# A change to a kernel

A Trainium2 kernel in Tile. Each change is traced through the code before it is run; then its result is given, and at the end why.

## The inputs

From the reference program:

~~~python
kernel_name = 'mk_decoder_preln_d2_seqx_r4_004f61'
~~~

The reference program's inputs, by name, type and shape:

~~~text
x: float32 [32, 100, 256]
ctx_768: float32 [32, 361, 192]
mask_BxS2_bk0: bool [32, 361]
mask_1x1xSxS2_bk0: bool [1, 1, 100, 361]
L0_attn_w_qkv: float32 [256, 768]
L0_attn_w_proj: float32 [256, 256]
L0_xattn_ln_x_g: float32 [192]
L0_xattn_ln_x_b: float32 [192]
L0_xattn_ln_l_g: float32 [256]
L0_xattn_ln_l_b: float32 [256]
L0_xattn_qn_g: float32 [64]
L0_xattn_kn_g: float32 [64]
L0_xattn_Wq: float32 [256, 256]
L0_xattn_Wkv: float32 [512, 192]
L0_xattn_Wlkv: float32 [512, 256]
L0_xattn_Wo: float32 [256, 256]
L0_xattn_bo: float32 [256]
L0_ffn_in_proj_w: float32 [768, 256]
L0_ffn_in_proj_b: float32 [768]
L0_ffn_out_proj_w: float32 [256, 256]
L0_ffn_out_proj_b: float32 [256]
L0_ffn_gate_w: float32 [8, 256]
L0_ffn_gate_b: float32 [8]
L0_ffn_expert_w: float32 [8, 256, 256]
L0_ffn_expert_b: float32 [8, 256]
L0_ffn_ln1_w: float32 [256]
L0_ffn_ln1_b: float32 [256]
L0_ffn_ln2_w: float32 [256]
L0_ffn_ln2_b: float32 [256]
L1_attn_wq: float32 [256, 256]
L1_attn_bq: float32 [256]
L1_attn_wk: float32 [256, 256]
L1_attn_bk: float32 [256]
L1_attn_wv: float32 [256, 256]
L1_attn_bv: float32 [256]
L1_attn_wo: float32 [256, 256]
L1_attn_bo: float32 [256]
L1_attn_w1: float32 [16, 256]
L1_attn_b1: float32 [256]
L1_attn_w2: float32 [256, 16]
L1_attn_b2: float32 [16]
L1_attn_hadamard: float32 [8, 8]
L1_attn_rot: float32 [16, 8, 3]
L1_xattn_ln_gamma: float32 [256]
L1_xattn_ln_beta: float32 [256]
L1_xattn_Wq: float32 [256, 1024]
L1_xattn_Wkv: float32 [192, 2048]
L1_xattn_Wo: float32 [1024, 256]
L1_xattn_bo: float32 [256]
L1_ffn_shared_w1: float32 [1024, 256]
L1_ffn_shared_w2: float32 [256, 1024]
L1_ffn_experts_w1: float32 [8, 1024, 256]
L1_ffn_experts_w2: float32 [8, 256, 1024]
L1_ffn_gate_w: float32 [8, 256]
~~~

## The kernel

This version passes the check below. Parts that the changes do not touch are left out, as marked.

~~~python
from contextlib import ExitStack
import numpy as np
import concourse.bass as bass
import concourse.tile as tile
from concourse import mybir
from concourse.masks import make_identity
from concourse._compat import with_exitstack
F32 = mybir.dt.float32
U8 = mybir.dt.uint8
U32 = mybir.dt.uint32
I32 = mybir.dt.int32
AF = mybir.ActivationFunctionType
ALU = mybir.AluOpType
AX = mybir.AxisListType
P = 128
B, T, D = 32, 100, 256
S2, DC = 361, 192
G = 4
NG = B // G
GT = G * T
H = 16
XH = 4
E = 8
HID = 1024
NTOK = B * T
NCH = NTOK // 128
TILES = (2 * NTOK + E * 127) // 128
ROW = D + E + 1
# ... lines 29 to 43 left out
    at, out = 0, {}
# ... lines 45 to 51 left out
def kernel_body(ctx: ExitStack, tc: tile.TileContext, io: dict, out: bass.AP):
# ... lines 53 to 87 left out
    def bc(ap, axis, n):
        ap = ap.unsqueeze(axis)
        shape = list(ap.shape)
        shape[axis] = n
        return ap.to_broadcast(shape)
# ... lines 93 to 99 left out
    def evac_affine(dst, src, scale=None, bias=None):
# ... lines 101 to 106 left out
        elif scale is None:
            nc.vector.tensor_scalar(dst, src, bias, None, ALU.add)
        elif bias is None:
# ... lines 110 to 177 left out
    xrows = [xpool.tile([T, G, ROW], F32, tag=f"x{g}", name=f"x{g}") for g in range(NG)]
# ... lines 179 to 182 left out
    def open_weights(n, bufs=1):
# ... lines 184 to 204 left out
    for g in range(1, NG):
        load_x(g)
    def heads_attention(pool, w, wo, bias, norm, turn, res, fill):
        qTs, kTs, vas, sms, exs, eTs, backs, oTs, turned_ = {}, {}, {}, {}, {}, {}, {}, {}, {}
        def queries_or_keys(g, m):
# ... lines 210 to 218 left out
            if m < 2:
                for e, keep in enumerate((col("even"), col("odd"))):
# ... lines 221 to 225 left out
                    elif e == 0:
# ... lines 227 to 229 left out
            elif bias is None:
# ... lines 231 to 263 left out
            tok = slice(i * T, (i + 1) * T)
            both = [sc_tile() for _ in range(2)]
            for j in range(4):
                for r in range(4):
                    p0, c, e = 32 * r, j // 2, j % 2
                    nc.tensor.matmul(
                        both[r // 2][:T, r % 2, j * T : (j + 1) * T],
                        qTs[g][p0 : p0 + 32, e, c, tok], kTs[g][p0 : p0 + 32, c, tok],
                        start=True, stop=True,
                    )
            return both
        def masked(s, hf, ps):
            sm = pool.tile([T, 8, T], F32, tag="s", name="s", bufs=3)
            nc.vector.tensor_tensor(
                sm.rearrange("p (r j) k -> p r j k", r=2),
                ps[:T, :, :GT].rearrange("p r (j k) -> p r j k", k=T),
                bc(bc(causal, 1, 4), 1, 2), ALU.add,
            )
            sms[s, hf] = sm
        def lowered(s, hf):
            sm = sms[s, hf]
            nmx = small.tile([T, 8], F32, tag="nmx", name="nmx")
            nc.vector.tensor_reduce(nmx, sm, AX.X, ALU.max, negate=True)
            nc.gpsimd.tensor_tensor(sm, sm, bc(nmx, 2, T), ALU.add)
        def exponentials(s, hf):
            ex = pool.tile([T, 8, T], F32, tag="ex", name="ex", bufs=4)
            nc.scalar.activation(ex, sms.pop((s, hf)), AF.Exp, scale=0.25)
            exs[s, hf] = ex
        def turn_weights(s):
            for r in range(4):
                pt = mm_tile()
                for j in range(4):
                    nc.tensor.transpose(
                        pt[:T, j * T : (j + 1) * T], exs[s, r // 2][:, 4 * (r % 2) + j, :],
                        ident[:T, :T],
                    )
                eT = pool.tile([T, 4, T], F32, tag="eT", name="eT", bufs=5)
                nc.scalar.copy(eT.rearrange("p j q -> p (j q)"), pt[:T, :GT])
                eTs[s, r] = eT
            exs.pop((s, 0)), exs.pop((s, 1))
        def sums(s):
            po = mm_tile()
            for r in range(4):
                for j in range(4):
                    h0 = (8 * (j // 2) + 2 * r + j % 2) * 17
                    nc.tensor.matmul(
                        po[32 * j : 32 * j + 32, r * T : (r + 1) * T], vas[s][:, h0 : h0 + 32],
                        eTs[s, r][:, j, :], start=True, stop=True, tile_position=(0, 32 * j),
                    )
            back = pool.tile([P, GT], F32, tag="back", name="back")
            nc.scalar.copy(back, po[:, :GT])
            backs[s] = back
            vas.pop(s)
        def divided(s):
            pt = mm_tile()
            for r in range(4):
                nc.tensor.transpose(
                    pt[:T, r * P : (r + 1) * P], backs[s][:, r * T : (r + 1) * T], ident
                )
            p3 = pt[:T, :].rearrange("p (h d) -> p h d", d=32)
            rc = small.tile([T, H], F32, tag="rc", name="rc")
            nc.vector.reciprocal(rc, p3[:, :, 16])
            o = pool.tile([T, H, 16], F32, tag="o", name="o")
            nc.vector.tensor_tensor(o, p3[:, :, 0:16], bc(rc, 2, 16), ALU.mult)
            backs[s] = o
        def turn_sums(s):
            pt = mm_tile()
            for c in range(2):
                nc.tensor.transpose(
                    pt[:, c * T : (c + 1) * T],
                    backs[s][:, 8 * c : 8 * c + 8, :].rearrange("p h d -> p (h d)"),
                    ident[:T, :T],
                )
            oT = pool.tile([P, 2, T], F32, tag="oT", name="oT")
            nc.scalar.copy(oT.rearrange("p c t -> p (c t)"), pt[:, : 2 * T])
            oTs[s] = oT
            backs.pop(s)
        def output(s):
            oT = oTs.pop(s)
            ps = mm_tile()
# ... lines 344 to 350 stand in the diff
                queries_or_keys(0, m)
            values(0)
            ps = scores(0)
            for hf in range(2):
# ... lines 355 to 361 stand in the diff
                more = s + 1 < B
                if more:
                    ps = scores(s + 1)
                    masked(s + 1, 0, ps[0])
                if g < NG:
                    if i == 0:
                        turned_[g] = turn(g)
                    for m in ((0,), (1,), (2, 3), ())[i]:
                        queries_or_keys(g, m)
                if i >= 1 and g + 1 < NG:
                    norm(g + 1, i - 1)
                fill(s, 0)
                if 1 <= s <= B:
                    divided(s - 1)
# ... lines 376 to 381 stand in the diff
                if more:
                    lowered(s + 1, 1)
                    values(s + 1)
                if 1 <= s <= B:
                    turn_sums(s - 1)
                if more:
                    exponentials(s + 1, 0)
                if s < B:
                    sums(s)
                fill(s, 2)
                if 1 <= s <= B:
                    output(s - 1)
                if more:
                    exponentials(s + 1, 1)
                fill(s, 3)
    w1 = open_weights(1)
    x0_wa = w1.tile([P, 512], F32, name="x0_wa")
    nc.sync.dma_start(x0_wa, io["x0_wkv"][0:P])
    x0_wb = w1.tile([P, 512], F32, name="x0_wb")
    for e in range(2):
        nc.sync.dma_start(x0_wb[64 * e : 64 * e + 64], io["x0_wkv"][P:DC])
    x0_wl = weight(w1, "x0_wl", D, 768)
    x0_wo = weight(w1, "x0_wo", D, D)
    with tc.tile_pool(name="a0", bufs=2) as pool:
        xns = {}
        def norm(g, part):
            if part == 1:
                xns[g] = stats(xs[g], G, tag="n")
            elif part == 2:
                xn = pool.tile([T, G, D], F32, tag="xn", name="xn")
                centered(xn, xs[g], G, xns[g])
                xns[g] = xn
        def turn_group(g):
            xT = pool.tile([P, 2, GT], F32, tag="xT", name="xT", bufs=3)
            transposed(xT, xns.pop(g), tiles=mm_tile)
            return xT, xT
        def res(s, ps):
            xi = xs[s // G][:, s % G, :]
            nc.vector.tensor_tensor(xi, xi, ps, ALU.add)
        def fill(s, part):
            pass
        fill.steps = 0
        heads_attention(pool, a0_w, a0_wo, None, norm, turn_group, res, fill)
    close_weights(0)
    w2 = open_weights(2)
    f0_w = weight(w2, "f0_w", D, 768)
    f0_wo = weight(w2, "f0_wo", D, D)
    f0_wg = weight(w2, "f0_wg", D, P)
    f0_we = weight(w2, "f0_we", D, E * D)
    f0_eb = plain(w2, "f0_eb", [E, D])
    rope = plain(w2, "rope", [P, 3, T])
    kch = CCH + [(S2, T)]
    NK = S2 + T
    with tc.tile_pool(name="x0", bufs=2) as pool, tc.tile_pool(name="x0p", bufs=1) as fixed:
        cbuf, kbuf, mbuf = [], [], []
        for n in range(2):
            cb = fixed.tile([P, 3, DC], F32, tag=f"cb{n}", name=f"cb{n}")
            nc.gpsimd.memset(cb[96:128, 2, :], 0.0)
            cbuf.append(cb)
            mb = fixed.tile([T, NK], F32, tag=f"mb{n}", name=f"mb{n}")
            nc.gpsimd.memset(mb[:, S2:], 0.0)
            mbuf.append(mb)
        for n in range(3):
            kb = fixed.tile([P, 5, D], F32, tag=f"kb{n}", name=f"kb{n}")
            nc.gpsimd.memset(kb[96:128, 2:5, :], 0.0)
            kbuf.append(kb)
        gains = fixed.tile([P, 1], F32, name="gains")
        nc.vector.tensor_scalar(gains, col("x0_qg"), col("x0_kg"), -0.125, ALU.mult, ALU.mult)
        def latents(g, part):
            if part < 2:
                lns[g] = stats(xs[g], G, twice=True, tag="l", half=part, got=lns.get(g))
            else:
                ln = pool.tile([T, G, D], F32, tag="ln", name="ln", bufs=1)
                centered(ln, xs[g], G, lns[g])
                lns[g] = ln
        def latents_turned(ln):
            lnT = pool.tile([P, 2, GT], F32, tag="lnT", name="lnT")
            transposed(lnT, ln, "x0_lg", "x0_lb", tiles=mm_tile)
            return lnT
        cbs, cns, cTs, kbs, kns, vbs, kTs, exs, eTs, oTs = {}, {}, {}, {}, {}, {}, {}, {}, {}, {}
# ... lines 462 to 558 left out
        def keys_normed(b):
# ... lines 560 to 563 left out
            nc.gpsimd.tensor_tensor(
                kn_.rearrange("p k (h d) -> p (k h) d", d=64),
                kbs.pop(b).rearrange("p k (h d) -> p (k h) d", d=64), bc(rn, 2, 64), ALU.mult,
# ... lines 567 to 632 left out
        def divided(b, c):
# ... lines 634 to 637 left out
            nc.gpsimd.tensor_tensor(ex[:, two], ex[:, two], bc(rc, 2, NK), ALU.mult)
# ... lines 639 to 679 left out
        def at(b, f, *args):
            if 0 <= b < B:
                f(b, *args)
        with in_order():
# ... lines 684 to 688 left out
            latents(0, 1)
            latents(0, 2)
            context_normed(1, 0)
            lnTs[0] = latents_turned(lns.pop(0))
            for n in range(-4, B + 1):
                at(n + 6, context)
                at(n + 2, mask, 0)
                at(n + 2, squares)
                at(n + 1, keys_turned, 0)
                at(n, divided, 1)
                at(n + 1, keys_turned, 1)
                at(n - 1, output)
                at(n + 2, roots)
                at(n + 3, own_keys_values)
                for k in range(4):
                    at(n, turn_weights, k)
                at(n + 5, context_normed, 1)
                if 0 <= n + 4 < B:
                    context_turned(n + 4, 0)()
                g = (n + 4) // G + 1
                if (n + 4) % G == 3 and g < NG:
                    lnTs[g] = latents_turned(lns.pop(g))
                g = (n + 5) // G
                if (n + 5) % G >= 1 and g + 1 < NG:
                    latents(g + 1, (n + 5) % G - 1)
                at(n + 6, context_normed, 0)
                at(n + 2, keys_normed)
                at(n + 2, mask, 1)
                at(n + 3, keys_values, 0)
                at(n + 3, keys_values, 1)
                for c in range(2):
                    at(n + 1, scores, c)
                at(n, sums)
                out_ = context_turned(n + 4, 1) if 0 <= n + 4 < B else None
                at(n + 1, exponentials, 0)
                at(n, sums_out)
                at(n + 1, exponentials, 1)
                if out_:
                    out_()
                at(n + 1, divided, 0)
    def top2(pool, val, n, iota8, np_=T):
        top = small.tile([P, G, 8], F32, tag="top", name="top")
        idx = small.tile([P, G, 8], U32, tag="idx", name="idx")
        idf = small.tile([P, G, 2], F32, tag="idf", name="idf")
        hot = small.tile([P, 2, G, 8], F32, tag="hot", name="hot")
        for i in range(n):
            nc.vector.max(top[:np_, i, :], val[:, i, :])
            nc.vector.max_index(idx[:np_, i, :], top[:np_, i, :], val[:, i, :])
        nc.vector.tensor_copy(idf[:np_, :n, :], idx[:np_, :n, 0:2])
        for k in range(2):
            nc.vector.tensor_tensor(
                hot[:np_, k, :n, :], bc(iota8[:np_], 1, n),
                idf[:np_, :n, k : k + 1].to_broadcast([np_, n, 8]), ALU.is_equal,
            )
        return top, hot
    close_weights(1)
    w3 = open_weights(3)
    a1_w = weight(w3, "a1_w", D, 768)
    a1_wo = weight(w3, "a1_wo", D, D)
    a1_w1 = w3.tile([P, 2, D], F32, name="a1_w1")
    nc.gpsimd.memset(a1_w1, 0.0)
    for r in range(4):
        for e in range(2):
            p0 = 32 * r + 16 * e
            nc.sync.dma_start(a1_w1[p0 : p0 + 16, e, :], io["a1_w1"])
    a1_w2t = plain(w3, "a1_w2t", [16, D])
    a1_b2 = plain(w3, "a1_b2", [16, 1])
    a1_had = plain(w3, "a1_had", [16, 16])
    a1_hadT = plain(w3, "a1_hadT", [16, P])
    a1_rot = plain(w3, "a1_rot", [P, 16])
    a1_im = plain(w3, "a1_im", [P, P])
    a1_sum = plain(w3, "a1_sum", [P, 4, 32])
    a1_sel = plain(w3, "a1_sel", [P, 2, 32])
    with tc.tile_pool(name="f0", bufs=2) as pool:
        xls = {}
        xrTs, xlTs = {}, {}
        def norm(g, part):
            if part == 0:
                xls[g] = stats(xs[g], G, tag="n", shift=True)
            elif part == 1:
# ... lines 769 to 775 stand in the diff
                    ps = mm_tile()
                    for i in range(G):
                        nc.tensor.transpose(
# ... lines 779 to 796 stand in the diff
            xi = xls[s // G][:, s % G, :]
            nc.vector.tensor_tensor(xi, xi, ps, ALU.add)
        x1s, x1Ts, wts, accs = {}, {}, {}, {}
        parts = {}
        wt_dram = dram.tile([NG, E * GT], F32, name="wt_dram")
        def rows_of(g, part):
            xl = xls[g]
            if part == 0:
                nc.gpsimd.tensor_tensor(xl, xl, bc(row("f0_bo"), 1, G), ALU.add)
            elif part == 1:
                parts[g] = stats(xl, G, tag="r", shift=True)
            else:
                x1 = pool.tile([T, G, D], F32, tag="x1", name="x1")
                scaled(x1, xl, G, parts[g])
                x1s[g] = x1
                xls.pop(g)
        def gating(g, part):
            if part == 0:
                x1T = pool.tile([P, 2, GT], F32, tag="x1T", name="x1T")
                transposed(x1T, x1s.pop(g), "f0_ln1w", "f0_ln1b", tiles=mm_tile)
                pg = mm_tile()
                project(
                    pg[:, :GT], [f0_wg[:, c, :] for c in range(2)],
                    [x1T[:, c, :] for c in range(2)],
                )
                lgT = small.tile([E, GT], F32, tag="wtT", name="lgT", bufs=2)
                nc.scalar.activation(lgT, pg[:E, :GT], AF.Identity, bias=col("f0_gb", 0, E))
                x1Ts[g], parts[g] = x1T, lgT
                return
            if part == 1:
                lgT = parts[g]
                pg = mm_tile()
                for i in range(G):
                    nc.tensor.transpose(
                        pg[:T, i * E : (i + 1) * E], lgT[:, i * T : (i + 1) * T], ident[:E, :E]
                    )
                lg = small.tile([T, G, E], F32, tag="lg", name="lg")
                p3 = pg[:T, : G * E].rearrange("p (g e) -> p g e", e=E)
                nmx = small.tile([T, G], F32, tag="nmg", name="nmg")
                nc.vector.tensor_reduce(nmx, p3, AX.X, ALU.max, negate=True)
                nc.vector.tensor_tensor(lg, p3, bc(nmx, 2, E), ALU.add)
                nc.scalar.activation(lg, lg, AF.Exp)
                parts[g] = lg
                return
            lg = parts.pop(g)
            sm = small.tile([T, G], F32, tag="smg", name="smg")
            nc.vector.tensor_reduce(sm, lg, AX.X, ALU.add)
            nc.vector.reciprocal(sm, sm)
            gt = small.tile([T, G, E], F32, tag="gt", name="gt")
            nc.vector.tensor_tensor(gt, lg, bc(sm, 2, E), ALU.mult)
            _, hot = top2(pool, gt, G, row("iota", P))
            wt = small.tile([T, G, E], F32, tag="wt", name="wt")
            nc.vector.tensor_tensor(wt, hot[:T, 0], hot[:T, 1], ALU.add)
            nc.vector.tensor_tensor(wt, wt, gt, ALU.mult)
            wts[g] = [wt]
        def gates_turned(g):
            wt = wts[g][0]
            pw = mm_tile()
            for i in range(G):
                nc.tensor.matmul(
                    pw[:E, i * T : (i + 1) * T], wt[:, i, :], ident[:T, :T],
                    start=True, stop=True,
                )
            wtT = small.tile([E, GT], F32, tag="wtT", name="wtT", bufs=2)
            evac(wtT, pw[:E, :GT])
            nc.sync.dma_start(wt_dram[g].rearrange("(e t) -> e t", e=E), wtT)
            wts[g] = wtT
        wbs, xgs = {}, {}
        def gate(n):
            if n < E * NG:
                g, e = n // E, n % E
                wb = pool.tile([P, GT], F32, tag="wb", name="wb", bufs=3)
                nc.sync.dma_start(
                    wb, wt_dram[g : g + 1, e * GT : (e + 1) * GT].to_broadcast([P, GT])
                )
# ... lines 872 to 878 stand in the diff
            ps = mm_tile()
            at = slice(m * P, (m + 1) * P)
            if i == 0:
                nc.tensor.matmul(ps[:, :GT], f0_eb[:, at], wts[g], start=True, stop=False)
                if m == 0:
                    accs[g] = pool.tile([P, 2, GT], F32, tag="acc", name="acc", bufs=1)
            for e in range(2 * i, 2 * i + 2):
                for k in range(2):
                    nc.tensor.matmul(
                        ps[:, :GT], f0_we[:, k, e * D + m * P : e * D + (m + 1) * P],
                        xgs[E * g + e][:, k, :], start=(i > 0 and e == 2 * i and k == 0),
                        stop=(e == 2 * i + 1 and k == 1),
                    )
            acc = accs[g][:, m, :]
            nc.vector.tensor_tensor(
                acc, ps[:, :GT], x1Ts[g][:, m, :] if i == 0 else acc, ALU.add
            )
            if m == 1:
                xgs.pop(E * g + 2 * i), xgs.pop(E * g + 2 * i + 1)
        def end(g, part):
            if part == 0:
                yo = pool.tile([T, G, D], F32, tag="x1", name="yo")
                acc = accs.pop(g)
                x1Ts.pop(g)
                for i2 in range(2):
                    pt = mm_tile()
                    for i in range(2):
                        for c in range(2):
                            tok = slice((2 * i2 + i) * T, (2 * i2 + i + 1) * T)
                            nc.tensor.transpose(
                                pt[:T, i * D + c * P : i * D + (c + 1) * P], acc[:, c, tok], ident
                            )
                    nc.scalar.copy(
                        yo[:, 2 * i2 : 2 * i2 + 2, :].rearrange("p g d -> p (g d)"), pt[:T, :]
                    )
                x1s[g, "end"] = yo
            elif part == 1:
                parts[g, "end"] = stats(x1s[g, "end"], G, tag="e", shift=True)
            else:
                yo = x1s.pop((g, "end"))
                scaled(yo, yo, G, parts.pop((g, "end")))
                nc.gpsimd.tensor_tensor(yo, yo, bc(row("f0_ln2w"), 1, G), ALU.mult)
                nc.gpsimd.tensor_tensor(yo, yo, bc(row("f0_ln2b"), 1, G), ALU.add)
# ... lines 922 to 947 stand in the diff
        )
    close_weights(2)
    w4 = open_weights(4)
    x1_wq = weight(w4, "x1_wq", D, 1024)
    x1_wa = w4.tile([P, 2048], F32, name="x1_wa")
    nc.sync.dma_start(x1_wa, io["x1_wkv"][0:P])
    x1_wbk = w4.tile([P, 4, P], F32, name="x1_wbk")
    x1_wbv = w4.tile([P, 1024], F32, name="x1_wbv")
    for e in range(2):
        half = slice(64 * e, 64 * e + 64)
        nc.sync.dma_start(
            x1_wbk[half],
            io["x1_wkv"][P:DC, 0:1024].rearrange("p (m e n) -> e p m n", e=2, n=P)[e],
        )
        nc.sync.dma_start(x1_wbv[half], io["x1_wkv"][P:DC, 1024:2048])
    x1_wo = weight(w4, "x1_wo", 1024, D)
    share_psum(sc=3, mm=2)
    with tc.tile_pool(name="a1", bufs=2) as pool, tc.tile_pool(name="a1p", bufs=1) as fixed:
        cs = fixed.tile([P, 2, 16], F32, name="cs")
        for k, shift in enumerate((np.pi / 2, 0.0)):
            a = fixed.tile([P, 16], F32, tag=f"ang{k}", name=f"ang{k}")
            t = fixed.tile([P, 16], F32, tag=f"turns{k}", name=f"turns{k}")
            nc.vector.tensor_scalar(a, a1_rot, 0.5, float(shift), ALU.mult, ALU.add)
            nc.vector.tensor_scalar(
                t, a, float(1 / (2 * np.pi)), 12582912.0, ALU.mult, ALU.add
            )
            nc.vector.tensor_scalar(
                t, t, 12582912.0, float(-2 * np.pi), ALU.subtract, ALU.mult
            )
            nc.vector.tensor_tensor(a, a, t, ALU.add)
            nc.vector.tensor_scalar(a, a, 3.1415925, -3.1415925, ALU.min, ALU.max)
            nc.scalar.activation(cs[:, k], a, AF.Sin)
        w2h = fixed.tile([P, 2, 32], F32, name="w2h")
        nc.gpsimd.memset(w2h, 0.0)
        for c in range(2):
            ps = mm_tile()
            nc.tensor.matmul(
                ps[:, :16], a1_w2t[:, c * P : (c + 1) * P], a1_had, start=True, stop=True
            )
            evac(w2h[:, c, 0:16], ps[:, :16])
        ps = mm_tile()
        nc.tensor.matmul(ps[:, :1], a1_hadT, a1_b2, start=True, stop=True)
        b2h = fixed.tile([P, 1], F32, name="b2h")
        nc.vector.tensor_copy(b2h, ps[:, :1])
        xns, xTs, qks, vms, mos = {}, {}, {}, {}, {}
        def project_group(g, part):
            if part == 0:
                xns[g] = stats(xs[g], G, tag="n")
            elif part == 1:
                xn = pool.tile([T, G, D], F32, tag="xn", name="xn", bufs=1)
                centered(xn, xs[g], G, xns[g])
                xns[g] = xn
            elif part < 4:
                c = part - 2
                if c == 0:
                    xTs[g] = pool.tile([P, 2, GT], F32, tag="xT", name="xT")
                ps = mm_tile()
                for i in range(G):
                    nc.tensor.transpose(
                        ps[:, i * T : (i + 1) * T], xns[g][:, i, c * P : (c + 1) * P],
                        ident[:T, :T],
                    )
                nc.vector.tensor_copy(xTs[g][:, c, :], ps[:, :GT])
            elif part < 8:
                m = part - 4
                if m == 0:
                    qks[g] = pool.tile([P, 2, 2, GT], F32, tag="qk", name="qk")
                ps = mm_tile()
                project(
                    ps[:, :GT], [a1_w[:, k, m * P : (m + 1) * P] for k in range(2)],
                    [xTs[g][:, k, :] for k in range(2)],
                )
                nc.vector.tensor_scalar(
                    qks[g][:, m // 2, m % 2, :], ps[:, :GT],
                    col(("a1_bq", "a1_bk")[m // 2], m % 2), None, ALU.add,
                )
            elif part == 8:
                xm = pool.tile([P, 2, G], F32, tag="xm", name="xm")
                nc.vector.tensor_reduce(
                    xm, xTs[g].rearrange("p c (i t) -> p c i t", t=T), AX.X, ALU.add
                )
                vms[g] = xm
            elif part == 9:
# ... lines 1031 to 1045 left out
                nc.gpsimd.tensor_tensor(own, bc(vm, 3, 32), bc(a1_sel, 2, G), ALU.mult)
# ... lines 1047 to 1057 left out
        def first(g, m, i):
# ... lines 1059 to 1125 left out
        def attend(g, part):
# ... lines 1127 to 1157 left out
            if part == 2:
                nc.gpsimd.tensor_tensor(xs[g], xs[g], bc(row("a1_bo"), 1, G), ALU.add)
# ... lines 1160 to 1172 left out
        with in_order():
            for part in range(11):
                project_group(0, part)
            for n in range(16 * NG + 12):
                g, at = n // 16, n % 16
                if n >= 4 and n - 4 < 16 * NG:
                    second((n - 4) // 16, (n - 4) % 16 // 4, n % 4)
                if g < NG:
                    first(g, at // 4, n % 4)
                for back, f, *args in around[at]:
                    if 0 <= g + back < NG and not (f is rotated and (g + back, *args) not in ys):
# ... lines 1184 to 1200 left out
    pos = w5.tile([T, 2, B], U32, name="pos1")
    base = w5.tile([P, E], F32, name="base1")
    nc.vector.tensor_scalar(base, row("iota", P), float(RG), None, ALU.mult)
    before = w5.tile([T, 2, P], F32, name="before")
# ... lines 1205 to 1209 left out
    gated = {}
    def gating(pool, g, part):
        own = slice(g * G, (g + 1) * G)
        if part == 0:
            gated[g] = stats(xs[g], G, tag="n")
        elif part == 1:
            centered(xs[g], xs[g], G, gated[g])
# ... lines 1217 to 1219 left out
        elif part == 2:
            gT = pool.tile([P, 2, GT], F32, tag="lnT", name="gT", bufs=1)
            transposed(gT, xs[g], tiles=mm_tile)
            gated[g] = gT
        elif part == 3:
            pg = mm_tile()
            for i in range(G):
                project(
                    pg[:T, i * E : (i + 1) * E],
                    [gated[g][:, c, i * T : (i + 1) * T] for c in range(2)],
# ... lines 1230 to 1249 left out
            gated[g] = df, hots, hs, hc, hh
        elif part == 4:
            df, hots, hs, hc, hh = gated[g]
# ... lines 1253 to 1257 left out
            gates = xrows[g][:, :, D : D + E]
            nc.vector.tensor_tensor(gates, hots[:T, 0], bc(g0, 2, E), ALU.mult)
            nc.vector.tensor_tensor(hots[:T, 1], hots[:T, 1], bc(g1, 2, E), ALU.mult)
            nc.vector.tensor_tensor(gates, gates, hots[:T, 1], ALU.add)
        else:
            df, hots, hs, hc, hh = gated.pop(g)
# ... lines 1264 to 1276 left out
            at = w5.tile([T, G, E], F32, tag="at", name="at", bufs=2)
            nc.vector.tensor_tensor(
                at, pl[:T, :n].rearrange("p (i e) -> p i e", e=E), bc(base[:T], 1, G), ALU.add
# ... lines 1280 to 1292 left out
    with tc.tile_pool(name="x1", bufs=2) as pool, tc.tile_pool(name="x1p", bufs=1) as fixed:
# ... lines 1294 to 1306 left out
        some = fixed.tile([T, 2], F32, name="some")
# ... lines 1308 to 1410 left out
        def divided(u):
# ... lines 1412 to 1414 left out
            nc.gpsimd.tensor_tensor(ex, ex, bc(rc, 2, S2), ALU.mult)
# ... lines 1416 to 1489 left out
        NU = 4 * B
        qTs, kTs, vbs, exs, oTs, held, lns, lowered = {}, {}, {}, {}, {}, {}, {}, {}
        def part_of(n):
# ... lines 1493 to 1495 left out
            if g > 0 and 5 <= at < 9:
                gating(pool, g - 1, at - 3)
            if g + 1 < NG:
# ... lines 1499 to 1504 left out
        def norms_of(n):
            g, at = n // 16, n % 16
            if g > 0 and at in (3, 4):
                gating(pool, g - 1, at - 3)
            if g + 1 < NG and at in (5, 6):
                normed(g + 1, at - 5)
        def turn_of(n):
            if n >= 0:
                if n % 4 == 0 and n // 4 + 2 < B:
# ... lines 1514 to 1548 left out
        with in_order():
# ... lines 1550 to 1559 left out
            for part in range(3):
                finish(NG - 1, part)
# ... lines 1562 to 1598 left out
    def get(t):
        xg = blocks.tile([P, ROW], F32, tag="xg", name="xg", bufs=6)
        at = nc.sync.value_load(rows_at[0:1, t : t + 1], min_val=0, max_val=E * RG)
        load = nc.sync.dma_start(xg, sorted_dram[bass.ds(at, P), :])
# ... lines 1603 to 1610 left out
        xgs[t] = xg
    with tc.tile_pool(name="f1s", bufs=2, side="right") as pool, in_order(SP):
        xns_, xTs_, hTs, accs, held = {}, {}, {}, {}, {}
# ... lines 1614 to 1675 left out
        def blocks_of():
# ... lines 1677 to 1680 left out
            first = pool.tile([P, E], F32, tag="first", name="first", bufs=1)
            nc.vector.tensor_scalar(first, iota8, float(RG), None, ALU.mult)
            nc.vector.tensor_tensor(nb, base, first, ALU.subtract)
# ... lines 1684 to 1689 left out
            nc.vector.scalar_tensor_tensor(first, nb, -128.0, first, ALU.mult, ALU.add)
            le = pool.tile([P, TILES, E], F32, tag="le", name="le", bufs=1)
            nc.vector.tensor_tensor(le, bc(iota_f, 2, E), bc(end, 1, TILES), ALU.is_ge)
# ... lines 1693 to 1698 left out
            nc.vector.tensor_tensor(
                onehot, bc(iota8, 1, TILES), bc(ef, 2, E), ALU.is_equal
            )
            nc.vector.tensor_tensor(le, onehot, bc(first, 1, TILES), ALU.mult)
# ... lines 1703 to 1717 left out
        gating(pool, NG - 1, 0)
# ... lines 1719 to 1721 left out
        gating(pool, NG - 1, 1)
# ... lines 1723 to 1725 left out
        for n in range(len(units) + 2):
# ... lines 1727 to 1739 left out
            if n in (4, 8, 12, 14):
                gating(pool, NG - 1, {4: 2, 8: 3, 12: 4, 14: 5}[n])
            if n == 18:
                blocks_of()
            if n >= 16 and n % 2 == 0 and n < 32:
                nc.gpsimd.tensor_copy(pace, hTs[units[n]][0:1, 0:1])
                for k in range(2):
                    b = B - G + (n - 16) // 2
# ... lines 1748 to 1773 left out
    with tc.tile_pool(name="f1u", bufs=2, side="right") as pool, in_order(SP):
# ... lines 1775 to 1785 left out
        def first(t):
# ... lines 1787 to 1799 left out
        def second(t):
            e, hT, xg = experts_.pop(t), hgTs.pop(t), xgs.pop(t)
# ... lines 1802 to 1808 left out
            nc.vector.tensor_tensor(ge, xg[:, D : D + E], onehot[:, t, :], ALU.mult)
# ... lines 1810 to 1812 left out
            nc.gpsimd.indirect_dma_start(
                acc_dram[:, :],
                bass.IndirectOffsetOnAxis(
                    ap=xg[:, D + E : ROW].bitcast(U32), axis=0
# ... lines 1817 to 1819 left out
        for t in range(-2, TILES):
# ... lines 1821 to 1826 left out
            if 0 <= t + 1 < TILES:
                first(t + 1)
# ... lines 1829 to 1847 left out
def _layout(a):
# ... lines 1849 to 1854 left out
    rope = np.stack([cos[:, 0::2].T, sin[:, 0::2].T, sin[:, 1::2].T], axis=1).astype(f)
# ... lines 1856 to 1894 left out
    return {
# ... lines 1896 to 1900 left out
        "causal": causal, "rope": rope, "a1_sel": sel,
# ... lines 1902 to 1923 left out
def kernel(**inputs):
# ... lines 1925 to 1938 left out
    return r.results[0]["out_x"].reshape(B, T, D)
~~~

## The check

Each version is built for the chip and then run in the instruction-level simulator with its race detector on. The run must end, and the outputs must be finite and agree with the reference within bounds. A version can fail by a data race, a semaphore race, a deadlock, NaN or inf, wrong values, a read of memory that it has not written, or a refusal by the build. The simulator fills memory that was never written with NaN and refuses most reads of bytes that still belong to an earlier tile. Tile gives a tile its slot at its first write; tiles of one tag take their slots in the order in which the code first writes them, while other ready work may be reordered; a deadlock over slots is found when the kernel is built.

## Change 1, to the kernel above

~~~diff
--- before.py
+++ after.py
@@ -344,7 +344,7 @@
             project(ps[:T, :D], [oT[:, k, :] for k in range(2)], [wo[:, k, :] for k in range(2)])
             res(s, ps[:T, :D])
         with in_order():
-            for part in range(3):
+            for part in range(4):
                 norm(0, part)
             turned_[0] = turn(0)
             for m in range(4):
@@ -355,7 +355,7 @@
                 masked(0, hf, ps[hf])
                 lowered(0, hf)
                 exponentials(0, hf)
-            for part in range(3):
+            for part in range(4):
                 norm(1, part)
             for s in range(B + 1 + fill.steps):
                 g, i = s // G + 1, s % G
@@ -376,6 +376,8 @@
                 if more:
                     lowered(s + 1, 0)
                     masked(s + 1, 1, ps[1])
+                if i == 3 and g + 1 < NG:
+                    norm(g + 1, 3)
                 if s < B:
                     turn_weights(s)
                 fill(s, 1)
@@ -769,7 +771,7 @@
                 xl = pool.tile([T, G, D], F32, tag="xl", name="xl", bufs=3)
                 scaled(xl, xs[g], G, xls[g])
                 xls[g] = xl
-            else:
+            elif part == 2:
                 xl2 = xls[g].rearrange("p g (d two) -> p g d two", two=2)
                 xlT = xlTs[g] = pool.tile([P, 2, GT], F32, tag="xlT", name="xlT")
                 for c in range(2):
@@ -779,18 +781,19 @@
                             ps[:, i * T : (i + 1) * T], xl2[:, i, :, c], ident[:T, :T]
                         )
                     nc.scalar.copy(xlT[:, c, :], ps[:, :GT])
+            if part == 3:
+                xlT = xlTs[g]
                 xrT = xrTs[g] = pool.tile([P, 2, GT], F32, tag="xrT", name="xrT")
                 xwT = pool.tile([P, 2, GT], F32, tag="xwT", name="xwT", bufs=1)
                 l4, r4, w4 = (
                     x.rearrange("p c (i t) -> p c i t", t=T) for x in (xlT, xrT, xwT)
                 )
-                first = nc.vector if g < 2 else nc.gpsimd
-                first.tensor_tensor(r4, l4, bc(bc(rope[:, 0], 1, G), 1, 2), ALU.mult)
+                nc.vector.tensor_tensor(r4, l4, bc(bc(rope[:, 0], 1, G), 1, 2), ALU.mult)
                 for c in range(2):
-                    nc.gpsimd.tensor_tensor(
+                    nc.vector.tensor_tensor(
                         w4[:, c], l4[:, 1 - c], bc(rope[:, 1 + c], 1, G), ALU.mult
                     )
-                nc.gpsimd.tensor_tensor(xrT, xrT, xwT, ALU.add)
+                nc.vector.tensor_tensor(xrT, xrT, xwT, ALU.add)
         def turn_group(g):
             return xrTs.pop(g), xlTs.pop(g)
         def res(s, ps):
@@ -872,7 +875,8 @@
                 wbs[n] = wb
         def gated(n):
             if n < E * NG:
-                xg = pool.tile([P, 2, GT], F32, tag="xg", name="xg")
+                tag = "xg" if n < 2 * (B - 2 * G) else ("xg", "xlT", "xrT")[n // 2 % 3]
+                xg = pool.tile([P, 2, GT], F32, tag=tag, name="xg")
                 nc.vector.tensor_tensor(xg, x1Ts[n // E], bc(wbs.pop(n), 1, 2), ALU.mult)
                 xgs[n] = xg
         def experts(g, i, m):
@@ -922,26 +926,33 @@
                 nc.gpsimd.tensor_tensor(xs[g], xs[g], yo, ALU.add)
         def fill(s, part):
             g, i = s // G, s % G
+            n = 2 * (s - 2 * G - 1)
+            if part % 3 == 0:
+                upto = n + part // 3 + 1
+                if s >= B:
+                    upto += 2
+                if s < B + G:
+                    upto = min(upto, E * (NG - 1) - 1)
+                while done[0] <= min(upto, E * NG - 1):
+                    gated(done[0])
+                    if done[0] % E != 5:
+                        gate(done[0] + 3)
+                    done[0] += 1
             if 1 <= g <= NG:
                 for at, f, *args in (
                     (3, rows_of, 0), (4, rows_of, 1), (6, rows_of, 2), (9, gating, 0),
-                    (10, gating, 1), (12, gating, 2), (14, gates_turned),
+                    (10, gating, 1), (11, gating, 2), (14, gates_turned),
                 ):
                     if 4 * i + part == at:
                         f(g - 1, *args)
                         if at == 14:
-                            for n in range(3 if g == 1 else 1):
-                                gate(E * (g - 1) + n)
+                            for k in range(3 if g == 1 else 1):
+                                gate(E * (g - 1) + k)
             if 3 <= g and i == 1 and part in (0, 1, 3):
                 end(g - 3, part)
-            n = 2 * (s - 2 * G - 1)
             if part in (1, 2) and 0 <= n < E * NG:
                 experts(n // E, n % E // 2, part - 1)
-            n += part // 3 + 1
-            if part % 3 == 0 and 0 <= n < E * NG:
-                gated(n)
-                if n % E != 5:
-                    gate(n + 3)
+        done = [0]
         fill.steps = 2 * G + 1
         heads_attention(
             pool, f0_w, f0_wo, ("f0_bq", "f0_bk", "f0_bv"), norm, turn_group, res, fill
~~~

### Trace

1. Hunks in order.
 - `range(3)` becomes `range(4)` for `norm(0, part)` and `norm(1, part)`.
 - `norm(g + 1, 3)` is added at `i == 3`, before `turn_weights(s)`.
 - f0's `norm` is split: part 2 fills `xlT`, part 3 fills `xrT` and `xwT`; the rope products move to the Vector engine.
 - `gated` picks its tag from `xg`, `xlT`, `xrT` when n >= 48.
 - `fill` moves gating to its front and drives it with a counter `done[0]`, two further ahead from s = 32, capped at 55 until s = 36.
 - `gating` part 2 moves from slot 12 to slot 11; a loop variable becomes `k`; `done = [0]` is new.

2. Does `norm(…, 3)` break the a0 user? Its `norm` tests `part == 1` and `elif part == 2` only, so part 3 does nothing there, and a0's `fill` is `pass`. That closes it for a0.

3. f0's part 3 reads `xlTs[g]`. For g = 0 and 1 the prologue runs part 2 and then part 3. For later groups, `norm(g + 1, i - 1)` at i = 3 runs part 2 near the top of the step, and the new call follows in the same step. `turn(g)` pops both at the next i = 0. The name is written before every read.

4. Are the Vector operands legal? `r4`, `l4`, `w4` and `rope` are all SBUF tiles starting at partition 0, with 128 partitions. Two SBUF inputs therefore start in the same quadrant, so the hang the Trainium skill describes for unequal start quadrants does not apply.

5. Moving `gating` part 2 to slot 11 puts it at i = 2, part 3. Part 1 at slot 10 has already set `parts[g] = lg`, and `gates_turned` at slot 14 follows. The order of producers and consumers holds. `done` is bound before `heads_attention` is called.

6. The `done` loop on its first trips, with n = 2(s − 9). At s = 8, part 3, upto = −2 + 2 = 0: `gated(0)`, then `gate(3)`. At s = 9, part 0, upto = 1: `gated(1)`; experts use xg 0 and 1 in parts 1 and 2; part 3 has upto = 2: `gated(2)`. This matches the old schedule. Tag `xg` has the pool's 2 slots: `gated(2)` takes the slot of 0 after both experts calls that read 0.

7. A middle trip: s = 31, n = 44. Part 3 gives upto = 46, so done = 47 afterwards. Tiles 45 and 46 then hold the two `xg` slots, and 45's last reader, `experts` at s = 31 part 2, is already issued.

8. Step s = 32: n = 46, part 0. upto = 46 + 1, then `if s >= B: upto += 2` gives 49; the cap of 55 does not bind. The loop emits `gated(47)`, `gated(48)` and `gated(49)` in one call. Tags: 47 < 48 gives `xg`; 48 // 2 % 3 = 0 gives `xg`; 49 also gives `xg`. So four tiles 46 to 49 share tag `xg`, which has 2 slots.

9. Who frees 46? `experts(n // E, n % E // 2, part - 1)` at s = 32 is `experts(5, 3, 0)` in part 1 and `experts(5, 3, 1)` in part 2. Both read `xgs[46]` and `xgs[47]`. Both come after part 0 in the code. Hence the first write of 48 is placed before the last reads of the tile whose slot it must take.

10. Can the wait resolve through the other engines? The order at s = 32 is `fill(32, 0)`, `divided(31)`, `fill(32, 1)`, `turn_sums(31)`, `fill(32, 2)`, `output(31)`.
 - Vector: `gated(48)` comes first, then `divided(31)`'s `reciprocal` and `tensor_tensor` that write `o`.
 - TensorE: transposes of `divided(31)`, matmuls of `experts(5, 3, 0)`, then `turn_sums(31)`, which transposes `backs[31]` = `o`, and only then `experts(5, 3, 1)`.
 - `gated(48)` needs `experts(5, 3, 1)`; that stands behind `turn_sums(31)`; that needs `o`; `o` stands behind `gated(48)` on the Vector queue.
 This is a closed cycle if each engine issues in code order. The loop is inside `with in_order():`, whose body is left out; its name and its use around these loops point to code order. The Trainium skill states that the Vector queue is strict FIFO and that TensorE matmuls start and complete in program order, so a stream issued this way cannot step around the blocked write.

11. Could the scheduler instead delay `gated(48)`? If `in_order` allowed ready work to pass it, `divided(31)` and the experts could run and release slot 46. The deadlock would then dissolve, so later places still matter.

12. Tags later on: 50 and 51 use `xlT`, 52 and 53 `xrT`, 54 and 55 `xg`, 56 and 57 `xlT`. The last `turn` is at s = 24; the last `values(31)` call is at s = 30. Tile 50 comes at s = 32, part 3, so the borrowed slots have no later attention user in code order.

13. `gate` runs three ahead of `gated`, while the cap limits only `gated`. At s = 34, n = 50: part 0 has upto = 53, part 3 has upto = 54. `gated(54)` has 54 % 8 = 6, so `gate(57)` is issued. It reads `wt_dram[7:8, GT:2*GT]`.
 Row 7 is written by `gates_turned(7)`, called when g = 8 and 4i + part = 14, that is s = 35, part 2. `gate(58)` at s = 35, part 0 is early too. No guard stands in `gate` beyond `n < E * NG`.
 Dependency tracking would order that later write after the read, not before it. Row 7 is unwritten then, so `gate(57)` would read NaN.

14. Old order for comparison: `gated(54)` at s = 35, part 3 followed `gates_turned(7)` in part 2. The earlier trips keep this: `gated(5)` at s = 11 part 0 skips `gate(8)`, part 2 issues it, and part 3 issues `gate(9)`. The fault of step 13 belongs to the +2 advance alone.

15. Weighing. Two faults stand on the printed lines: the slot cycle at tile 48 on tag `xg` (s = 32), and the read of `wt_dram` row 7 before its write (s = 34). The first is met while the kernel is built, ahead of any simulation, provided `in_order` holds the engines to code order; the second would follow as an unwritten read or NaN if it does not. The forecast is a deadlock over the `xg` slots.

Verdict before the run: it deadlocks (chance of passing: 3 in 100).

### Result

The version deadlocked.

~~~text
DeadlockException: Deadlock detected!
Tile xg_14608 (needed by I-14609, InstTensorTensor from kernel.py::880) is waiting for a slot of tag 'xg' (without tag= or offset=, a tile's tag is its name) of pool 'f0' (bufs=2); all of that tag's slots are held by xg_14600, xg_14604.
Tile wb_14610 (needed by I-14611, InstDMACopy from kernel.py::872) is waiting for a slot of tag 'wb' (without tag= or offset=, a tile's tag is its name) of pool 'f0' (bufs=3); all of that tag's slots are held by wb_14588, wb_14602, wb_14606.
If the tiles on a line above must be live at the same time, raise bufs= for their tag or give some of them another tag.
  line 1947, in kernel: with tile.TileContext(nc) as tc:
~~~

## Trying a fix

Steps 8 to 10 found it: `xg_14600`, `xg_14604` and `xg_14608` are 46, 47 and 48; `wb_14610` is 48's following `gate(51)`, waiting behind it. Pair 48, 49 needs a borrowed tag. Step 13's early row-7 reads need the cap at 53.

~~~diff
--- before.py
+++ after.py
@@ -876,5 +876,5 @@
         def gated(n):
             if n < E * NG:
-                tag = "xg" if n < 2 * (B - 2 * G) else ("xg", "xlT", "xrT")[n // 2 % 3]
+                tag = "xg" if n < 2 * (B - 2 * G) else ("xlT", "xrT", "xg")[n // 2 % 3]
                 xg = pool.tile([P, 2, GT], F32, tag=tag, name="xg")
                 nc.vector.tensor_tensor(xg, x1Ts[n // E], bc(wbs.pop(n), 1, 2), ALU.mult)
@@ -933,5 +933,5 @@
                     upto += 2
                 if s < B + G:
-                    upto = min(upto, E * (NG - 1) - 1)
+                    upto = min(upto, E * (NG - 1) - 3)
                 while done[0] <= min(upto, E * NG - 1):
                     gated(done[0])
~~~

Pairs from 48 now take `xlT`, `xrT`, `xg`; each reuses a pair whose experts were issued earlier, and attention's last likely `xlT` read is `values(31)` at s = 30. With 53 as the cap, `gate(57)` and `gate(58)` come at s = 36, after `gates_turned(7)` at s = 35. There four tiles, 54 to 57, are written in one call, into four free slots. The tiles add no space. Left-out lines and the Vector rope products remain the risk. Chance of passing: 88 in 100.

The patched version passed the check.

The patch cures the slot cycle: the version builds and passes, though it was not run on a chip. No run tested the cap of 53 alone. It gives up gating 54 and 55 ahead at s = 34 and 35. "each reuses a pair whose experts were issued earlier" is false for 48 to 51, which take attention's `xlT` and `xrT` slots; their last reads there partly rest on left-out lines, a guess.

## Why change 1 failed

The deciding rule comes from the message: a tile needs a free slot of its tag, so when all are held its first write waits for the last use of the tile it displaces. Where each engine keeps the code's order, that last use must not depend, through any engine's queue, on work that stands behind the write; here it did, as step 10 shows. Before the change, `fill` emitted at most one `gated` per part, so 48 came at s = 32, part 3, after the experts that read 46 and 47.

On a chip. The build stops while the instructions are being ordered, so no program exists and nothing reaches a chip.

The trace in hindsight. The forecast was right. Steps 8 to 10 decided it. Step 10 rested on the left-out body of `in_order`; the result settles step 11's doubt, since nothing stepped around the blocked write.

The second fault, step 13, was shown by no run. Its numbers recount correctly: `gate(57)` at s = 34, part 3 precedes `gates_turned(7)` at s = 35, part 2. The patched version lacks it, because its cap holds `gated(54)` and `gated(55)`, and with them gates 57 and 58, until s = 36.

To carry over. When a prefetch loop is allowed to run further ahead, list which tag each extra tile takes and check that the last use of the tile it displaces does not wait, through any engine's order, on work behind the new tile's write. Check also that the write of whatever its companion loads read stands before those loads in the code.
